# A change to a kernel

A Trainium2 kernel in raw Bass. Each change is traced through the code before it is run; then its result is given, and at the end why.

## The inputs

From the reference program:

~~~python
kernel_name = 'mk_adaln_d2_jaxref_r4_410e2c'
~~~

The reference program's inputs, by name, type and shape:

~~~text
L0_attn_x: float32 [8, 512, 256]
L0_attn_W_qkv: float32 [768, 256]
L0_attn_b_qkv: float32 [768]
L0_attn_W_out: float32 [256, 256]
L0_attn_b_out: float32 [256]
L0_ffn_cn_w1: float32 [256, 256]
L0_ffn_cn_b1: float32 [256]
L0_ffn_cn_w2: float32 [256, 128]
L0_ffn_cn_b2: float32 [128]
L0_ffn_cn_w3: float32 [128, 64]
L0_ffn_cn_b3: float32 [64]
L0_ffn_cn_w4: float32 [64, 1]
L0_ffn_cn_b4: float32 [1]
L0_ffn_gc_w1: float32 [256, 128]
L0_ffn_gc_b1: float32 [128]
L0_ffn_gc_w2: float32 [128, 64]
L0_ffn_gc_b2: float32 [64]
L0_ffn_gc_w3: float32 [64, 1]
L0_ffn_gc_b3: float32 [1]
L0_ffn_adaptive_range: float32 [1]
L0_c: float32 [8, 256]
L0_wmod: float32 [256, 1536]
L1_attn_W_qkv: float32 [3072, 256]
L1_attn_W_out: float32 [256, 512]
L1_ffn_gate_w: float32 [8, 256]
L1_ffn_w1: float32 [8, 256, 1024]
L1_ffn_w2: float32 [8, 1024, 256]
L1_c: float32 [8, 256]
L1_wmod: float32 [256, 1536]
~~~

## The kernel

This version passes the check below. Parts that the changes do not touch are left out, as marked.

~~~python
# ... lines 1 to 8 stand in the diff
P = 128
B, T, D = 8, 512, 256
NT = T // P
KC = D // P
EPS = 1e-5
H0, HD0, LB = 16, 16, 64
NBLK = T // LB
NR = P // 32
H1, HD1 = 8, 64
NHP = H1 // 2
CH1 = H1 * HD1
NU = NHP * NT
# ... lines 21 to 27 stand in the diff
NMOD = 6 * KC
ROWS = [[GA], [GA, GB]]
GROUPS = [(0, 6), (6, 2)]
GROUP_ROWS = [slice(0, 6 * E), slice(64, 64 + 2 * E)]
# ... lines 32 to 39 left out
    for half in range(2):
# ... lines 41 to 50 left out
    for pair in range(NT // 2):
# ... lines 52 to 86 left out
        steps = [("weigh", b, n - 1)] if n >= 1 else []
# ... lines 88 to 104 left out
def tail_chunks(b):
    yield [("x1_load", b, 0)]
    for pair in range(NT // 2):
        yield [("out1", b, pair)]
    yield [("norm_t", b, 0)]
# ... lines 110 to 117 stand in the diff
        yield [("top", group, i)]
# ... lines 119 to 152 stand in the diff
    live = [[g, n, span, 0] for g, n, span in others]
    done = 0.0
    for free, weight, steps in main:
        order += steps
        done += weight
        for x in list(live):
            while x in live and free and x[3] / x[1] * x[2] * total < done:
                x[3] += 1
                chunk = next(x[0], None)
                if chunk is None:
                    live.remove(x)
                else:
                    order += chunk
    while live:
        for x in list(live):
            chunk = next(x[0], None)
            if chunk is None:
                live.remove(x)
            else:
                order += chunk
def late(n, chunks):
    for _ in range(n):
        yield []
    yield from chunks
def all_steps():
    order = [("mod_load", 0, 0), ("x0", 0, 0), ("mod_load", 1, 0), ("silu", 0, 0), ("w0_load", 0, 0), ("norm", 0, 0),
             ("cols", 0, 0), ("rows", 0, 0), ("setup0", 0, 0)]
    first = [c for c in block0_chunks(0)][4:]
    beside = [[("silu", 1, 0)], [("cols", 1, 0)], [("rows", 1, 0)], [("w1_load", 0, 0)]]
    for chunk in first:
# ... lines 183 to 212 stand in the diff
    if step in ("su", "turn"):
        return banks_of(n % NT)
    return PRODUCTS.get(step, 0)
def banks_of(t):
    return 1 if t < 2 else 2
def place_of(t, h):
# ... lines 219 to 235 stand in the diff
    def __call__(self, name, shape, dtype=F32):
        size = 2 if dtype == BF16 else 4
        for n in shape[1:]:
            size *= n
        t = self.nc.alloc_sbuf_tensor_at(name, shape, dtype, offset=self.at)
        self.at += (size + 31) // 32 * 32
        assert self.at <= self.end, (name, self.at, self.end)
        return t
class Norm:
    def __init__(self, sb, name):
        self.stats = sb(name + "_stats", [P, NT, 6])
        self.mv = sb(name + "_mv", [P, NT, 2])
        self.rstd = sb(name + "_rstd", [P, NT])
        self.xn = sb(name + "_xn", [P, NT, D])
class Constants:
    def __init__(self, sb):
        self.ident = sb("ident", [P, P])
        self.identb = sb("identb", [P, P], BF16)
        self.above = sb("above", [P, P], BF16)
# ... lines 255 to 260 stand in the diff
        self.ones = sb("ones", [3, P], BF16)
        self.power = sb("power", [P, NT])
class Modulation:
    def __init__(self, keep, sb, layer, w):
        n = f"m{layer}"
        self.w = w
        self.cols = keep(n + "cols", [P, B, NMOD])
        self.cT = sb(n + "cT", [P, KC, B])
        self.th = sb(n + "th", [P, KC, B])
        self.sil = sb(n + "sil", [P, KC, B])
        self.size = sb(n + "size", [P, B, NMOD])
        self.rows = sb(n + "rows", [B, len(ROWS[layer]) * D])
        self.rsize = sb(n + "rsize", [B, len(ROWS[layer]) * D])
# ... lines 274 to 283 left out
        self.w1 = sb("cw1", [P, KC, D])
        self.w2 = sb("cw2", [P, KC, P])
# ... lines 286 to 288 left out
        self.b1 = sb("cb1", [P, KC])
# ... lines 290 to 303 left out
        self.norm = Norm(sb, "n0")
# ... lines 305 to 321 left out
class Block1:
    def __init__(self, sb):
        self.wout = sb("wout1", [P, NHP, D])
        self.wgate = sb("wgate", [P, KC, E])
        self.x = sb("x1s", [P, NT, D])
        self.ga = sb("ga1", [P, D])
        self.norm = Norm(sb, "n1")
        self.tmp = self.norm.xn[:, 0:2, :]
        self.oT = sb("oT1", [P, NHP, T])
        self.hTt = sb("hT1t", [P, KC, T])
        self.pr = sb("pr1", [P, B, NT, E])
# ... lines 333 to 339 stand in the diff
        self.hT = sb("hT1", [P, KC, T])
        self.vc = sb("vc1", [P, NT, CH1])
        self.setup_at = sb.at
        self.qu, self.ku, self.vu = (sb(n + "1", [P, T]) for n in ("qu", "ku", "vu"))
        self.qc, self.kc = ([sb(f"{n}1{i}", [P, T]) for i in range(2)] for n in ("qc", "kc"))
        w = P * NT * (NT + 1) // 2
        self.look = sb("look", [P, 2, w])
        self.term = sb("term", [P, 2, w])
        self.th = [sb(f"th1{i}", [P, 2, T]) for i in range(2)]
        self.s = [sb(f"s1{i}", [P, 2, T]) for i in range(2)]
        self.pT = sb("pT1", [P, 2, T])
        self.mn = [sb(f"mn1{i}", [P, 2]) for i in range(2)]
# ... lines 352 to 380 stand in the diff
    "x0_in", "ga0_in", "x1_out", "stats", "mv", "rstd", "xn", "mx0", "exp0", "ri0", "x0_mid", "gf_base", "cycle",
    "h_next", "h_gated", "xf",
# ... lines 383 to 400 stand in the diff
        self.const = Constants(low)
        mod_keep = low
# ... lines 403 to 421 stand in the diff
    full, drained, banks = k.full, k.drained, k.banks
    te.wait_ge(s["const_pool"], N_POOL_CONST)
    te.wait_ge(s["const_dve"], 1)
    for step, b, n in k.order:
# ... lines 426 to 726 left out
        elif step == "probs":
            i, nth = at[step, b, n, 0]
            te.wait_ge(drained[i], nth - 1)
            te.wait_ge(s["probs_ready"], b + 1)
# ... lines 731 to 733 left out
        elif step == "pos":
# ... lines 735 to 738 left out
            for t in range(NT):
# ... lines 740 to 815 stand in the diff
    full, drained, banks = k.full, k.drained, k.banks
    scales = [HD1 ** -0.5, 1.0, 0.5, HD1 ** -0.5, -1.0]
    for step, b, n in k.order:
        if step == "silu":
            a.wait_ge(s[f"c_in{b}"], 16)
            a.activation(k.mod[b].th[:, :, :], k.mod[b].cT[:, :, :], ACT.Tanh, scale=0.5).then_inc(s["mod_th"], 1)
# ... lines 822 to 972 left out
        elif step == "sc":
            t, g = n % NT, b * NU + n
            w = (t + 1) * P
            for h in range(2):
                i, nth = at[step, b, n, h]
                a.wait_ge(drained[i], nth)
                a.activation(b1.s[g % 2][:, h, 0:w], b1.s[g % 2][:, h, 0:w], ACT.Exp, bias=b1.mn[g % 2][:, h:h + 1],
                             scale=-1.0, accum_out=b1.sums[g % 2][:, h:h + 1]).then_inc(s["exp"], 1)
        elif step == "o_out":
            a.wait_ge(s["attended"], b * NHP + n + 1)
            a.copy(b1.oT[:, n, :], banks[2][:, :]).then_inc(s["o"], 1)
        elif step == "feat_t":
            cols = k.mod[1].cols
            for c in range(KC):
                i, nth = at[step, b, n, c]
                a.wait_ge(full[i], nth)
                a.activation(b1.hTt[:, c, :], banks[i][:, :], ACT.Identity, bias=cols[:, b, SB + c:SB + c + 1],
                             scale=cols[:, b, CB + c:CB + c + 1]).then_inc(drained[i], 1)
        elif step == "gate":
            i, nth = at[step, b, n, 0]
# ... lines 993 to 1011 stand in the diff
def vector_engine(k):
    v, s, c_, b0, b1, ex, at = k.nc.vector, k.sem, k.const, k.b0, k.b1, k.ex, k.at
    full, drained, banks = k.full, k.drained, k.banks
# ... lines 1015 to 1020 stand in the diff
    def normalise(norm, x, stats, mv, rstd, xn, nth):
        for t in range(NT):
            v.bn_stats(norm.stats[:, t, :], x[:, t, :]).then_inc(stats, 1)
        v.wait_ge(stats, NT * nth)
        for t in range(NT):
            v.bn_aggr(norm.mv[:, t, :], norm.stats[:, t, :]).then_inc(mv, 1)
        v.wait_ge(rstd, 2 * nth)
# ... lines 1028 to 1034 stand in the diff
            v.wait_ge(s[f"c_in{b}"], 16)
            v.wait_ge(s["mod_th"], b + 1)
            v.scalar_tensor_tensor(out=mod.th[:, :, :], in0=mod.th[:, :, :], scalar=1.0, in1=mod.cT[:, :, :],
                                   op0=ALU.add, op1=ALU.mult).then_inc(s["mod_row"], 1)
            n_row += 1
            v.wait_ge(s["mod_row"], n_row)
            v.tensor_scalar(mod.sil[:, :, :], mod.th[:, :, :], 0.5, None, ALU.mult).then_inc(s["mod_sil"], 1)
        elif step == "cols":
            cols, size, done = k.mod[b].cols, k.mod[b].size, s["mod_col"]
# ... lines 1044 to 1263 left out
        elif step == "out1":
# ... lines 1265 to 1273 left out
            v.tensor_tensor(b1.tmp, banks[i][:, :].rearrange("p (i n) -> p i n", i=2),
                            b1.ga[:, :].unsqueeze(1).to_broadcast([P, 2, D]), ALU.mult).then_inc(drained[i], 1)
            v.wait_ge(drained[i], nth)
            xt = b1.x[:, 2 * n:2 * n + 2, :]
            v.tensor_tensor(xt, xt, b1.tmp, ALU.add).then_inc(s["x2_mid"], 1)
# ... lines 1279 to 1281 left out
        elif step == "gate":
            i, nth = at[step, b, n, 0]
            view = banks[i][:, 0:NT * E].rearrange("p (t e) -> p t e", e=E)
            v.wait_ge(full[i], nth)
            v.tensor_reduce(b1.pm[:, :, 0], view, AX.X, ALU.max).then_inc(s["gate_step"], 1)
# ... lines 1287 to 1293 stand in the diff
            v.wait_ge(s["gate_step"], 3 * b + 2)
# ... lines 1295 to 1313 stand in the diff
            v.max(top, src).then_inc(s["top"], 1)
# ... lines 1315 to 1321 stand in the diff
            v.tensor_tensor_scan(rows, left, left, 0.0, ALU.add, ALU.max).then_inc(s["rank"], 1)
            v.wait_ge(s["rank"], 4 * b + 2)
            v.tensor_tensor(rows, rows, left, ALU.mult).then_inc(s["rank"], 1)
            v.wait_ge(s["rank"], 4 * b + 3)
            v.tensor_scalar(rows, rows, -1.0, None, ALU.add).then_inc(s["rank"], 1)
        elif step == "pos":
            first, nb = GROUPS[b]
            i, nth = at[step, b, n, 0]
# ... lines 1330 to 1423 stand in the diff
    done = s["const_pool"]
    def select(out, compare, fill, base, step, n, mult, nth):
        g.wait_ge(done, nth)
        g.affine_select(out=out, in_=out, compare_op=compare, fill=fill, base=base, pattern=[[step, n]],
                        channel_multiplier=mult).then_inc(done, 1)
    g.memset(c_.ident[:, :], 0.0).then_inc(done, 1)
    select(c_.ident[:, :], ALU.not_equal, 1.0, 0, -1, P, 1, 1)
    g.memset(c_.above[:, :], 0.0).then_inc(done, 1)
    select(c_.above[:, :], ALU.is_ge, BIG, 0, -1, P, 1, 3)
    g.memset(c_.fold[:, :], 0.0).then_inc(done, 1)
# ... lines 1434 to 1444 stand in the diff
    def inverse_root(norm, mv, rstd, nth):
        g.wait_ge(mv, NT * nth)
        g.tensor_scalar(norm.rstd[:, :], norm.mv[:, :, 1], EPS, None, ALU.add).then_inc(rstd, 1)
        g.wait_ge(rstd, 2 * nth - 1)
        g.tensor_tensor(norm.rstd[:, :], norm.rstd[:, :], c_.power[:, :], ALU.pow).then_inc(rstd, 1)
    for step, b, n in k.order:
# ... lines 1451 to 1471 left out
        elif step == "term":
# ... lines 1473 to 1477 left out
            g.affine_select(out=diagonal, in_=diagonal, compare_op=ALU.is_ge, fill=0.0, base=0,
                            pattern=[[0, 2], [1, P]], channel_multiplier=-1).then_inc(s["look_ready"], 1)
        elif step == "weigh":
            u = b * NU + n
            w = (n % NT + 1) * P
            g.wait_ge(s["inverse"], u + 1)
# ... lines 1484 to 1515 stand in the diff
                         ).then_inc(s[f"c_in{b}"], 16)
# ... lines 1517 to 1537 left out
        elif step == "fin0":
# ... lines 1539 to 1541 left out
            sp.dma_start(rows_of("x1", b), b0.x[:, :, :]).then_inc(s["x1_out"], 16)
        elif step == "x1_load":
            sp.wait_ge(s["x1_out"], 16 * (b + 1))
            if b == 0:
                sp.wait_ge(s["rows_out1"], 16)
            else:
                sp.wait_ge(s["x2_out"], 16 * b)
                sp.wait_ge(s["xn_t"], NT * b)
            sp.dma_start(b1.x[:, :, :], rows_of("x1", b)).then_inc(s["x1_in"], 16)
# ... lines 1551 to 1613 stand in the diff
    scalar_engine(k)
# ... lines 1615 to 1634 left out
~~~

## The check

Each version is built for the chip and then run in the instruction-level simulator with its race detector on. The run must end, and the outputs must be finite and agree with the reference within bounds. A version can fail by a data race, a semaphore race, a deadlock, NaN or inf, wrong values, a read of memory that it has not written, or a refusal by the build. The simulator fills memory that was never written with NaN and refuses most reads of bytes that still belong to an earlier tile.

## Change 1, to the kernel above

~~~diff
--- before.py
+++ after.py
@@ -1,8 +1,10 @@
+from itertools import chain
 import concourse.bass as bass
 from concourse import mybir
 F32 = mybir.dt.float32
 BF16 = mybir.dt.bfloat16
 I32 = mybir.dt.int32
+U32 = mybir.dt.uint32
 ALU = mybir.AluOpType
 ACT = mybir.ActivationFunctionType
 AX = mybir.AxisListType
@@ -21,7 +23,8 @@
 E, F = 8, 1024
 FC = F // P
 CAP = 2 * T // E
-NG = 2 * E
+NQ = B // 2
+FIRST = 4
 BIG = 1e30
 CYCLES = 3
 SA, CA, GA, SB, CB, GB = (KC * i for i in range(6))
@@ -110,8 +113,11 @@
     yield []
     yield [("feat_t", b, 0)]
     yield [("gate", b, 0)]
+    yield []
+    yield [("softmax", b, 0)]
+    yield []
     yield [("probs", b, 0)]
-NTAIL = 8
+NTAIL = 10
 def choose_chunks(group):
     yield []
     for i in range(CAP // 8):
@@ -119,34 +125,47 @@
     yield [("rank", group, 0)]
     yield [("pos", group, 0)]
 NCHOOSE = 19
-def experts_chunks(pair, first):
-    yield [("e_load", pair, 0), ("pick", pair, 0)]
-    if first:
-        yield [("e_weights", pair, 1)]
-    yield [("gather", pair, 0), ("turn_e", pair, 0), ("pick", pair, 1)]
-    for u in range(NG):
-        yield [("hidden", pair, u)]
-        steps = []
-        if u == 2:
-            steps.append(("split", pair, 1))
-        if u == E + 2 and pair + 1 < B // 2:
-            steps.append(("split", pair + 1, 0))
-        if u + 1 < NG:
-            steps.append(("gather", pair, u + 1))
-        yield steps
-        steps = []
-        if u > 0:
-            steps.append(("scatter", pair, u - 1))
-        if u + 1 < NG:
-            steps.append(("turn_e", pair, u + 1))
-        if u + 2 < NG:
-            steps.append(("pick", pair, u + 2))
-        if u - 1 == E - 1:
-            steps.append(("store", pair, 0))
-        yield steps
-        yield [("output", pair, u)]
-    yield [("scatter", pair, NG - 1), ("store", pair, 1)]
-NMOE = 66
+def expert_units():
+    units = []
+    for n in range(E + FIRST):
+        e = n % E
+        if n < FIRST:
+            pairs = range(NQ - 1)
+        elif n < E:
+            pairs = range(NQ)
+        else:
+            pairs = [NQ - 1]
+        units += [(e, q, n) for q in pairs]
+    return units
+UNITS = expert_units()
+NUNIT = len(UNITS)
+LAST_OF = [max(m for m in range(NUNIT) if UNITS[m][2] == n) for n in range(E + FIRST)]
+NBUF = 3
+FIRST_LATE = min(m for m in range(NUNIT) if UNITS[m][1] == NQ - 1)
+def experts_chunks(m):
+    if m == 0:
+        yield [("gb_load", 0, 0)] + [("weights", n, 0) for n in range(NBUF)] + [("pick", 0, 0)]
+        yield [("index", 0, 0), ("fetch", 0, 0), ("pick", 1, 0)]
+        yield [("index", 1, 0), ("fetch", 1, 0), ("pick", 2, 0)]
+        yield []
+        yield []
+        yield [("turn_x", 0, 0)]
+    steps = []
+    if m + 2 < NUNIT:
+        steps += [("index", m + 2, 0), ("fetch", m + 2, 0)]
+    if m + 3 < NUNIT:
+        steps += [("pick", m + 3, 0)]
+    yield steps + [("hidden", m, 0)]
+    yield [("hidden", m, 1)]
+    if m + 1 < NUNIT:
+        yield [("turn_x", m + 1, 0)]
+    yield [("hidden", m, 2)]
+    yield [("hidden", m, 3)]
+    for i in range(2):
+        yield [("output", m, i)]
+    n = UNITS[m][2]
+    if m == LAST_OF[n] and n + NBUF < E + FIRST:
+        yield [("weights", n + NBUF, 0)]
 def interleave(order, main, *others):
     main = list(main)
     total = sum(weight for _, weight, _ in main)
@@ -183,30 +202,29 @@
         order += chunk
         if beside:
             order += beside.pop(0)
+    beside_last = 6
     for b in range(B):
         others = []
         if b + 1 < B:
             others.append((block0_chunks(b + 1), N0, 0.9))
-        if b:
+        else:
+            chunks = [c for m in range(beside_last) for c in experts_chunks(m)]
+            others.append((iter([[]] * 4 + chunks), 4 + len(chunks), 1.0))
+        if b == B - 2:
+            others.append((chain(late(6, tail_chunks(b - 1)), choose_chunks(0)), 6 + NTAIL + NCHOOSE, 0.95))
+        elif b:
             others.append((late(6, tail_chunks(b - 1)), 6 + NTAIL, 0.6))
-        if b == B - 1:
-            order += [("e_weights", 0, 0), ("e_first", 0, 0)]
-            others.append((iter([[], [], [], [("split", 0, 0)]]), 4, 0.2))
-            others.append((choose_chunks(0), NCHOOSE, 0.9))
         interleave(order, attention_chunks(b), *others)
-    def last_choice():
-        yield from tail_chunks(B - 1)
-        yield from choose_chunks(1)
-    order.append(("e_begin", 0, 0))
-    interleave(order, ((True, 1.0, c) for c in experts_chunks(0, True)), (last_choice(), NTAIL + NCHOOSE, 0.6))
-    for pair in range(1, B // 2):
-        for chunk in experts_chunks(pair, False):
+    main = [(True, 1.0, c) for m in range(beside_last, FIRST_LATE - 3) for c in experts_chunks(m)]
+    interleave(order, main, (chain(tail_chunks(B - 1), choose_chunks(1)), NTAIL + NCHOOSE, 0.8))
+    for m in range(FIRST_LATE - 3, NUNIT):
+        for chunk in experts_chunks(m):
             order += chunk
     return order
 PRODUCTS = {"feat": KC, "kq": 2, "v": 1, "sc0": 1, "tp0": 1, "pv0": 1, "fold0": 1, "out0": 1, "gc": 1, "cn1": KC,
             "cn2": 1, "cn3": 1, "cn4": 1, "fin0": NT // 2, "vc": 1, "proj": 1, "look": 2, "term": 2, "sc": 2,
-            "out1": 1, "feat_t": KC, "gate": 1, "probs": 1, "pos": 1, "gather": 1, "turn_e": 1,
-            "hidden": 2, "output": 1, "cols": 1}
+            "out1": 1, "feat_t": KC, "gate": 1, "probs": 1, "pos": 1, "index": 1, "turn_x": 1, "hidden": 1,
+            "output": 1, "cols": 1}
 def products(step, b, n):
     if step == "rows":
         return len(ROWS[b])
@@ -219,17 +237,15 @@
     return (0, h * (t + 1) * P) if t < 2 else (h, 0)
 def psum_places(order):
     at, had = {}, [0] * 8
-    turn = {}
-    experts = False
+    turn = -1
+    banks = (0, 1, 3, 4, 5, 6, 7)
     for step, b, n in order:
-        experts = experts or step == "e_begin"
         for i in range(products(step, b, n)):
-            banks = (4, 5, 6, 7) if experts else (0, 1, 3, 4, 5, 6, 7)
-            turn[banks] = turn.get(banks, -1) + 1
-            bank = banks[turn[banks] % len(banks)]
+            turn += 1
+            bank = banks[turn % len(banks)]
             had[bank] += 1
             at[step, b, n, i] = bank, had[bank]
-    return at, had
+    return at
 class Arena:
     def __init__(self, nc, at, end):
         self.nc, self.at, self.end = nc, (at + 31) // 32 * 32, end
@@ -255,6 +271,8 @@
         self.fold = sb("fold", [P, LB])
         self.iota_i = sb("iota_i", [P, P], I32)
         self.iota = sb("iota", [P, P])
+        self.tok_i = sb("tok_i", [P, 1], I32)
+        self.tile_i = sb("tile_i", [P, NT], I32)
         self.parity = sb("parity", [P, 2])
         self.group = sb("group", [P, P // HD0])
         self.sign = sb("sign", [P, 1])
@@ -333,7 +351,10 @@
         self.pm = sb("pm1", [P, NT, 3])
         self.rows = sb("rows", [96 + E, T])
         self.prT = self.rows[96:96 + E, :]
+        self.left = sb("left", [GROUP_ROWS[1].stop, T])
         self.top = sb("top8", [GROUP_ROWS[1].stop, 8])
+        self.rest = sb("rest", [P, NT, E])
+        self.sel = sb("sel", [P, B, NT, E, 5], BF16)
         self.pos = sb("pos", [P, NT, B * E])
         self.attention_at = sb.at
         self.wqkv = sb("wqkv1", [P, KC, 6 * CH1])
@@ -352,29 +373,18 @@
         self.sums = [sb(f"sums{i}", [P, 2]) for i in range(2)]
         self.ri = [sb(f"ri1{i}", [P, 2]) for i in range(2)]
 class Experts:
-    def __init__(self, early, late):
-        self.w1, self.w2 = [], []
-        self.n_early = (early.end - early.at - 3 * 4 * NT * D) // (4 * (KC * F + FC * D))
-        for e in range(E):
-            sb = early if e < self.n_early else late
-            self.w1.append(sb(f"ew1{e}", [P, KC, F]))
-            self.w2.append(sb(f"ew2{e}", [P, FC, D]))
-        sb = late
-        places = (early, late)
-        self.gb = [early(f"gbe{i}", [P, D]) for i in range(2)]
-        self.tokens = [place(f"tokens{i}", [P, 3, NT, D], BF16) for i, place in enumerate(places)]
-        self.probs = [place(f"probs{i}", [P, 3, NT, E], BF16) for i, place in enumerate(places)]
-        self.rest = early("rest", [P, NT, E])
-        self.left = early("left", [GROUP_ROWS[1].stop, T])
-        self.stage = early("stage", [P, NT, D])
-        self.x = sb("xe", [P, NT, D])
-        self.pick = [sb(f"pick{i}", [P, NT, P], BF16) for i in range(2)]
-        self.gate = [sb(f"gate{i}", [P, 1]) for i in range(2)]
-        self.spread = [sb(f"spread{i}", [P, T], BF16) for i in range(2)]
-        self.h2parts = [sb(f"h2p{i}", [P, 3, D], BF16) for i in range(2)]
-        self.xin = [sb(f"xin{i}", [P, KC, P]) for i in range(2)]
-        self.h1 = [sb(f"h1{i}", [P, FC, P]) for i in range(2)]
-        self.h2 = [place(f"h2{i}", [P, D]) for i, place in enumerate(places)]
+    def __init__(self, sb):
+        self.w1 = [sb(f"ew1{i}", [P, KC, F]) for i in range(NBUF)]
+        self.w2 = [sb(f"ew2{i}", [P, FC, D]) for i in range(NBUF)]
+        self.gb = sb("gbe", [P, B, D])
+        self.pick = [sb(f"pick{i}", [P, 2, NT, P], BF16) for i in range(2)]
+        self.rows = [sb(f"xrows{i}", [P, D]) for i in range(4)]
+        self.xin = [sb(f"xin{i}", [P, KC, 2, P]) for i in range(2)]
+        self.h1 = sb("h1", [P, FC, 2 * P])
+        self.y = [sb(f"y{i}", [P, D]) for i in range(3)]
+        self.gate = sb("gates", [P, NUNIT, 2])
+        self.index = sb("indices", [P, NUNIT, 2], U32)
+        self.token = sb("token", [P, 2])
 SEMAPHORES = [
     "const_pool", "const_dve", "w0_in", "w1_in", "setup_dve", "setup_pool",
     "c_in0", "c_in1", "wm_in0", "wm_in1", "mod_th", "mod_sil", "mod_col", "mod_row", "rows_out0", "rows_out1",
@@ -383,18 +393,17 @@
     "look_half", "look_ready", "th", "exp", "inverse", "weighted", "attended", "o",
     "x1_in", "ga1_in", "x2_mid", "x2_out", "xn_out", "stats_t", "mv_t", "rstd_t", "xn_t", "gate_step", "gate_exp",
     "probs_ready", "rows_in", "top", "left", "rank",
-    "xn_in", "gb_in", "x2_in", "split", "picked", "xin_ready", "gate_ready", "spread_ready", "h1_ready", "h2_ready",
-    "parts", "scattered", "y_temp", "y", "out_done",
+    "gb_in", "sel", "picked", "token", "fetched0", "fetched1", "fetched2", "fetched3", "added",
 ]
 class Kit:
     def __init__(self, nc, d):
         self.nc, self.d = nc, d
         self.order = all_steps()
-        self.at, self.had = psum_places(self.order)
+        self.at = psum_places(self.order)
         self.sem = {n: nc.alloc_semaphore(n) for n in SEMAPHORES}
         self.full = [nc.alloc_semaphore(f"full{i}") for i in range(8)]
         self.drained = [nc.alloc_semaphore(f"drained{i}") for i in range(8)]
-        self.expert_in = [nc.alloc_semaphore(f"expert{e}_in") for e in range(E)]
+        self.weights_in = [nc.alloc_semaphore(f"weights_in{i}") for i in range(NBUF)]
         self.banks = [nc.alloc_psum_tensor(f"bank{i}", [P, 512], F32) for i in range(8)]
         end = nc.sbuf_usable_end
         low = Arena(nc, nc.sbuf_base, end)
@@ -403,19 +412,18 @@
         keep_at = low.at
         low.at += 2 * 4 * B * NMOD
         self.b1 = Block1(low)
-        low.at += 4 * T * 2
         middle = low.at
         self.b0 = Block0(low)
         keep = Arena(nc, keep_at, end)
         setup = Arena(nc, self.b1.setup_at, middle)
         self.mod = [Modulation(keep, setup, layer, self.b1.wqkv[:, :, layer * 6 * D:(layer + 1) * 6 * D])
                     for layer in range(2)]
-        self.ex = Experts(Arena(nc, middle, end), Arena(nc, self.b1.attention_at, middle))
+        self.ex = Experts(Arena(nc, middle, end))
 def off(j):
     return P * j * (j + 1) // 2
 def toff(j):
     return P * (j * NT - j * (j - 1) // 2)
-N_POOL_CONST = 16
+N_POOL_CONST = 18
 HALVES = (slice(0, HD1), slice(HD1, 2 * HD1))
 def tensor_engine(k):
     te, s, c_, b0, b1, ex, at = k.nc.tensor, k.sem, k.const, k.b0, k.b1, k.ex, k.at
@@ -740,76 +748,54 @@
                 mm = te.transpose(banks[i][:, t * w:(t + 1) * w], b1.rows[rows, t * P:(t + 1) * P],
                                   c_.ident[rows, rows])
             mm.then_inc(full[i], 1)
-        elif step == "e_begin":
-            te.wait_ge(s["o"], B * NHP)
-            for i in (0, 1, 3):
-                te.wait_ge(drained[i], k.had[i])
-        elif step == "gather":
-            g = b * NG + n
-            which, e = n // E, n % E
-            i, nth = at[step, b, n, 0]
-            te.wait_ge(drained[i], nth - 1)
-            te.wait_ge(s["picked"], NT * (g + 1))
-            if e == 0:
-                te.wait_ge(s["split"], 8 * (2 * b + which + 1))
-            tokens, probs, pick = ex.tokens[which], ex.probs[which], ex.pick[n % 2]
-            for c in range(KC):
+        elif step == "index":
+            e, q, _ = UNITS[b]
+            i, nth = at[step, b, n, 0]
+            te.wait_ge(drained[i], nth - 1)
+            te.wait_ge(s["picked"], 2 * NT * (b + 1))
+            for h in range(2):
+                if b < NQ - 1 or b == FIRST_LATE:
+                    te.wait_ge(s["sel"], 4 * (2 * q + h + 1))
                 for t in range(NT):
-                    for part in range(3):
-                        te.matmul(banks[i][:, c * P:(c + 1) * P], tokens[:, part, t, c * P:(c + 1) * P], pick[:, t, :],
-                                  start=(t == 0 and part == 0), stop=(t == NT - 1 and part == 2))
-            for t in range(NT):
-                mm = te.matmul(banks[i][:, D:D + 3], pick[:, t, :], probs[:, :, t, e], start=(t == 0),
-                               stop=(t == NT - 1))
-            mm.then_inc(full[i], 1)
-        elif step == "turn_e":
-            g = b * NG + n
-            i, nth = at[step, b, n, 0]
-            te.wait_ge(drained[i], nth - 1)
-            te.wait_ge(s["picked"], NT * (g + 1))
-            for t in range(NT):
-                mm = te.matmul(banks[i][:, t * P:(t + 1) * P], ex.pick[n % 2][:, t, :], c_.identb[:, :], start=True,
-                               stop=True)
+                    mm = te.matmul(banks[i][:, 5 * h:5 * h + 5], ex.pick[b % 2][:, h, t, :],
+                                   b1.sel[:, 2 * q + h, t, e, :], start=(t == 0), stop=(t == NT - 1))
+            mm.then_inc(full[i], 1)
+        elif step == "turn_x":
+            i, nth = at[step, b, n, 0]
+            te.wait_ge(drained[i], nth - 1)
+            for h in range(2):
+                w = 2 * b + h
+                te.wait_ge(s[f"fetched{w % 4}"], 16 * (w // 4 + 1))
+                for c in range(KC):
+                    mm = te.transpose(banks[i][:, (2 * c + h) * P:(2 * c + h + 1) * P],
+                                      ex.rows[w % 4][:, c * P:(c + 1) * P], c_.ident[:, :])
             mm.then_inc(full[i], 1)
         elif step == "hidden":
-            g, e = b * NG + n, n % E
-            if b == 0 and n < E:
-                te.wait_ge(k.expert_in[e], 32)
-            te.wait_ge(s["xin_ready"], KC * (g + 1))
-            for half in range(2):
-                i, nth = at[step, b, n, half]
-                te.wait_ge(drained[i], nth - 1)
-                for q in range(FC // 2):
-                    f = half * (FC // 2) + q
-                    for kk in range(KC):
-                        mm = te.matmul(banks[i][:, q * P:(q + 1) * P], ex.w1[e][:, kk, f * P:(f + 1) * P],
-                                       ex.xin[n % 2][:, kk, :], start=(kk == 0), stop=(kk == KC - 1))
-                mm.then_inc(full[i], 1)
+            load = UNITS[b][2]
+            w1, xin = ex.w1[load % NBUF], ex.xin[b % 2]
+            if n == 0:
+                te.wait_ge(k.weights_in[load % NBUF], 32 * (load // NBUF + 1))
+                i, nth = at["turn_x", b, 0, 0]
+                te.wait_ge(drained[i], nth)
+            i, nth = at[step, b, n, 0]
+            te.wait_ge(drained[i], nth - 1)
+            for f in range(2):
+                for kk in range(KC):
+                    mm = te.matmul(banks[i][:, f * 2 * P:(f + 1) * 2 * P], w1[:, kk, (2 * n + f) * P:(2 * n + f + 1) * P],
+                                   xin[:, kk, :, :].rearrange("p h s -> p (h s)"), start=(kk == 0),
+                                   stop=(kk == KC - 1))
+            mm.then_inc(full[i], 1)
         elif step == "output":
-            g, e = b * NG + n, n % E
+            w2 = ex.w2[UNITS[b][2] % NBUF]
             i, nth = at[step, b, n, 0]
             te.wait_ge(drained[i], nth - 1)
             for f in range(FC):
-                if f % (FC // 2) == 0:
-                    j, ready = at["hidden", b, n, f // (FC // 2)]
+                if n == 0 and f % 2 == 0:
+                    j, ready = at["hidden", b, f // 2, 0]
                     te.wait_ge(drained[j], ready)
-                mm = te.matmul(banks[i][:, 0:D], ex.h1[n % 2][:, f, :], ex.w2[e][:, f, :], start=(f == 0),
+                mm = te.matmul(banks[i][:, 0:D], ex.h1[:, f, n * P:(n + 1) * P], w2[:, f, :], start=(f == 0),
                                stop=(f == FC - 1))
             mm.then_inc(full[i], 1)
-        elif step == "scatter":
-            g, e, which = b * NG + n, n % E, n // E
-            te.wait_ge(s["parts"], 4 * (g + 1))
-            i, nth = at["turn_e", b, n, 0]
-            te.wait_ge(drained[i], nth)
-            if e == 0 and b > 0:
-                te.wait_ge(s["y_temp"], 2 * (2 * (b - 1) + which + 1))
-            for t in range(NT):
-                acc = banks[2 * which + t // 2]
-                for part in range(3):
-                    mm = te.matmul(acc[:, t % 2 * D:(t % 2 + 1) * D], ex.spread[n % 2][:, t * P:(t + 1) * P],
-                                   ex.h2parts[n % 2][:, part, :], start=(e == 0 and t % 2 == 0 and part == 0),
-                                   stop=(e == E - 1 and t % 2 == 1 and part == 2), skip_group_check=True)
-            mm.then_inc(s["scattered"], 1)
 N_W0 = 21
 def scalar_engine(k):
     a, s, b0, b1, ex, at = k.nc.scalar, k.sem, k.b0, k.b1, k.ex, k.at
@@ -993,19 +979,9 @@
             a.wait_ge(drained[i], nth)
             a.activation(b1.pr[:, b, :, :], b1.pr[:, b, :, :], ACT.Exp).then_inc(s["gate_exp"], 1)
         elif step == "hidden":
-            for half in range(2):
-                i, nth = at[step, b, n, half]
-                a.wait_ge(full[i], nth)
-                a.activation(ex.h1[n % 2][:, half * (FC // 2):(half + 1) * (FC // 2), :],
-                             banks[i][:, :].rearrange("p (f s) -> p f s", s=P), ACT.Gelu).then_inc(drained[i], 1)
-        elif step == "output":
-            g = b * NG + n
             i, nth = at[step, b, n, 0]
             a.wait_ge(full[i], nth)
-            a.wait_ge(s["gate_ready"], g + 1)
-            if g >= 2:
-                a.wait_ge(s["parts"], 4 * (g - 1))
-            a.activation(ex.h2[n % 2][:, :], banks[i][:, 0:D], ACT.Copy, scale=ex.gate[n % 2][:, 0:1]
+            a.activation(ex.h1[:, 2 * n:2 * n + 2, :], banks[i][:, :].rearrange("p (f s) -> p f s", f=2), ACT.Gelu
                          ).then_inc(drained[i], 1)
 N_SETUP = 14
 N_COLS = 10
@@ -1015,6 +991,9 @@
     v.wait_ge(s["const_pool"], N_POOL_CONST)
     v.tensor_copy(c_.identb[:, :], c_.ident[:, :])
     v.tensor_copy(c_.iota[:, :], c_.iota_i[:, :])
+    for b in range(B):
+        v.tensor_copy(b1.sel[:, b, :, :, 3], c_.tok_i[:, 0:1].unsqueeze(2).to_broadcast([P, NT, E]))
+        v.tensor_copy(b1.sel[:, b, :, :, 4], c_.tile_i[:, :].unsqueeze(2).to_broadcast([P, NT, E]))
     v.tensor_reduce(c_.parity[:, :], c_.group[:, :].rearrange("p (g a) -> p a g", a=2), AX.X, ALU.add
                     ).then_inc(s["const_dve"], 1)
     v.wait_ge(s["const_dve"], 1)
@@ -1028,7 +1007,7 @@
         for t in range(NT):
             v.tensor_scalar(norm.xn[:, t, :], x[:, t, :], norm.mv[:, t, 0:1], norm.rstd[:, t:t + 1], ALU.subtract,
                             ALU.mult).then_inc(xn, 1)
-    n_setup, n_col, n_row, n_rank, n_split = 0, 0, 0, 0, 0
+    n_setup, n_col, n_row = 0, 0, 0
     for step, b, n in k.order:
         if step == "silu":
             mod = k.mod[b]
@@ -1287,7 +1266,7 @@
             v.wait_ge(s["gate_step"], 3 * b + 1)
             v.tensor_tensor(b1.pr[:, b, :, :], view, b1.pm[:, :, 0:1].to_broadcast([P, NT, E]), ALU.subtract
                             ).then_inc(drained[i], 1)
-        elif step == "probs":
+        elif step == "softmax":
             pr = b1.pr[:, b, :, :]
             v.wait_ge(s["gate_exp"], b + 1)
             v.tensor_reduce(b1.pm[:, :, 1], pr, AX.X, ALU.add).then_inc(s["gate_step"], 1)
@@ -1295,19 +1274,17 @@
             v.reciprocal(b1.pm[:, :, 2], b1.pm[:, :, 1]).then_inc(s["gate_step"], 1)
             v.wait_ge(s["gate_step"], 3 * b + 3)
             v.tensor_tensor(pr, pr, b1.pm[:, :, 2:3].to_broadcast([P, NT, E]), ALU.mult).then_inc(s["probs_ready"], 1)
+        elif step == "probs":
             i, nth = at[step, b, n, 0]
             v.wait_ge(full[i], nth)
             if b > 0:
                 v.wait_ge(s["rows_in"], 16 * b)
             v.tensor_copy(b1.prT, banks[i][0:E, :]).then_inc(drained[i], 1)
         elif step == "top":
-            rows, left, top = b1.rows[GROUP_ROWS[b], :], ex.left[GROUP_ROWS[b], :], b1.top[GROUP_ROWS[b], :]
+            rows, left, top = b1.rows[GROUP_ROWS[b], :], b1.left[GROUP_ROWS[b], :], b1.top[GROUP_ROWS[b], :]
             g = b * (CAP // 8) + n
             if n == 0:
                 v.wait_ge(s["rows_in"], 16 * (GROUPS[b][0] + GROUPS[b][1]))
-            if g == 0:
-                i, nth = at["feat", B - 1, 2, KC - 1]
-                v.wait_ge(full[i], nth)
             src = left if n else rows
             if g > 0:
                 v.wait_ge(s["left"], g)
@@ -1315,7 +1292,7 @@
             v.wait_ge(s["top"], g + 1)
             v.match_replace(left, top, src, -1.0).then_inc(s["left"], 1)
         elif step == "rank":
-            rows, left = b1.rows[GROUP_ROWS[b], :], ex.left[GROUP_ROWS[b], :]
+            rows, left = b1.rows[GROUP_ROWS[b], :], b1.left[GROUP_ROWS[b], :]
             v.wait_ge(s["left"], (b + 1) * (CAP // 8))
             v.tensor_scalar(left, left, 0.0, None, ALU.is_lt).then_inc(s["rank"], 1)
             v.wait_ge(s["rank"], 4 * b + 1)
@@ -1330,94 +1307,54 @@
             v.wait_ge(full[i], nth)
             v.tensor_copy(b1.pos[:, :, first * E:(first + nb) * E],
                           banks[i][:, 0:NT * nb * E].rearrange("p (t n) -> p t n", t=NT)).then_inc(drained[i], 1)
-        elif step == "e_begin":
-            v.wait_ge(s["o"], B * NHP)
-        elif step == "split":
-            batch = 2 * b + n
-            v.wait_ge(s["xn_in"], 16 * (batch + 1))
-            v.wait_ge(s["probs_ready"], batch + 1)
-            if batch >= 2:
-                i, nth = at["gather", b - 1, n * E + E - 1, 0]
+        elif step == "pick":
+            e, q, _ = UNITS[b]
+            if b == 0:
+                i, nth = at["feat", B - 1, 2, KC - 1]
                 v.wait_ge(full[i], nth)
-            rest = ex.rest
-            for parts, start, left in ((ex.tokens[n], ex.stage, ex.stage), (ex.probs[n], b1.pr[:, batch, :, :], rest)):
-                for h in range(2):
-                    src = start if h == 0 else left
-                    v.tensor_copy(parts[:, h, :, :], src[:, :, :]).then_inc(s["split"], 1)
-                    n_split += 1
-                    v.wait_ge(s["split"], n_split)
-                    out = parts[:, 2, :, :] if h else left[:, :, :]
-                    v.tensor_tensor(out, src[:, :, :], parts[:, h, :, :], ALU.subtract).then_inc(s["split"], 1)
-                    n_split += 1
-                    v.wait_ge(s["split"], n_split)
-            assert n_split == 8 * (batch + 1)
-        elif step == "pick":
-            g = b * NG + n
-            which, e = n // E, n % E
-            batch = 2 * b + which
-            if b == 0 or (b == 3 and e == 0):
-                group = 0 if batch < GROUPS[1][0] else 1
-                i, nth = at["pos", group, 0, 0]
+                v.wait_ge(s["x1_out"], 16 * B)
+            if b in (0, FIRST_LATE):
+                i, nth = at["pos", 0 if b == 0 else 1, 0, 0]
                 v.wait_ge(drained[i], nth)
-            if g >= 2:
-                i, nth = at["turn_e", (g - 2) // NG, (g - 2) % NG, 0]
+            if b >= 2:
+                i, nth = at["index", b - 2, 0, 0]
                 v.wait_ge(full[i], nth)
-            for t in range(NT):
-                v.tensor_scalar(ex.pick[n % 2][:, t, :], c_.iota[:, :],
-                                b1.pos[:, t, batch * E + e:batch * E + e + 1], None, ALU.is_equal
-                                ).then_inc(s["picked"], 1)
-        elif step == "gather":
-            g = b * NG + n
-            batch = 2 * b + n // E
+            for h in range(2):
+                for t in range(NT):
+                    col = (2 * q + h) * E + e
+                    v.tensor_scalar(ex.pick[b % 2][:, h, t, :], c_.iota[:, :], b1.pos[:, t, col:col + 1], None,
+                                    ALU.is_equal).then_inc(s["picked"], 1)
+        elif step == "index":
+            i, nth = at[step, b, n, 0]
+            v.wait_ge(full[i], nth)
+            view = banks[i][:, 0:10].rearrange("p (h a) -> p h a", h=2)
+            v.tensor_reduce(ex.gate[:, b, :], view[:, :, 0:3], AX.X, ALU.add)
+            v.tensor_reduce(ex.token[:, :], view[:, :, 3:5], AX.X, ALU.add).then_inc(s["token"], 1)
+            v.wait_ge(s["token"], b + 1)
+            v.tensor_copy(ex.index[:, b, :], ex.token[:, :]).then_inc(drained[i], 1)
+        elif step == "turn_x":
+            q = UNITS[b][1]
             cols = k.mod[1].cols
             i, nth = at[step, b, n, 0]
             v.wait_ge(full[i], nth)
-            if g >= 2:
-                j, old = at["hidden", (g - 2) // NG, (g - 2) % NG, 1]
-                v.wait_ge(full[j], old)
-            for c in range(KC):
-                v.tensor_scalar(ex.xin[n % 2][:, c, :], banks[i][:, c * P:(c + 1) * P],
-                                cols[:, batch, CB + c:CB + c + 1], cols[:, batch, SB + c:SB + c + 1], ALU.mult,
-                                ALU.add).then_inc(s["xin_ready"], 1)
-            if g >= 2:
-                j, old = at["output", (g - 2) // NG, (g - 2) % NG, 0]
-                v.wait_ge(drained[j], old)
-            v.tensor_reduce(ex.gate[n % 2][:, :], banks[i][:, D:D + 3], AX.X, ALU.add).then_inc(s["gate_ready"], 1)
-            v.wait_ge(s["gate_ready"], g + 1)
-            v.engine_nop().then_inc(drained[i], 1)
-        elif step == "turn_e":
-            g = b * NG + n
+            for h in range(2):
+                for c in range(KC):
+                    batch = 2 * q + h
+                    done = v.tensor_scalar(ex.xin[b % 2][:, c, h, :], banks[i][:, (2 * c + h) * P:(2 * c + h + 1) * P],
+                                           cols[:, batch, CB + c:CB + c + 1], cols[:, batch, SB + c:SB + c + 1],
+                                           ALU.mult, ALU.add)
+            done.then_inc(drained[i], 1)
+        elif step == "output":
+            q = UNITS[b][1]
+            w = 2 * b + n
+            if w == 0:
+                v.wait_ge(s["gb_in"], 16 * B)
+            if w >= 3:
+                v.wait_ge(s["added"], 16 * (w - 2))
             i, nth = at[step, b, n, 0]
             v.wait_ge(full[i], nth)
-            if g >= 2:
-                v.wait_ge(s["scattered"], g - 1)
-            v.tensor_copy(ex.spread[n % 2][:, :], banks[i][:, :]).then_inc(drained[i], 1)
-        elif step == "output" and b == B // 2 - 1 and n == NG - 1:
-            g = b * NG + n
-            h2, parts = ex.h2[n % 2], ex.h2parts[n % 2]
-            i, nth = at[step, b, n, 0]
-            v.wait_ge(drained[i], nth)
-            v.wait_ge(s["scattered"], g - 1)
-            v.wait_ge(s["parts"], 4 * g)
-            for h in range(2):
-                v.tensor_copy(parts[:, h, :], h2[:, :]).then_inc(s["parts"], 1)
-                v.wait_ge(s["parts"], 4 * g + 2 * h + 1)
-                v.tensor_tensor(parts[:, 2, :] if h else h2[:, :], h2[:, :], parts[:, h, :], ALU.subtract
-                                ).then_inc(s["parts"], 1)
-                v.wait_ge(s["parts"], 4 * g + 2 * h + 2)
-        elif step == "store":
-            batch = 2 * b + n
-            v.wait_ge(s["scattered"], b * NG + n * E + E)
-            v.wait_ge(s["gb_in"], 16 * (batch + 1))
-            v.wait_ge(s["x2_in"], 16 * (batch + 1))
-            v.wait_ge(s["split"], n_split)
-            gb = ex.gb[n][:, :].unsqueeze(1).to_broadcast([P, 2, D])
-            for j in range(2):
-                v.tensor_tensor(ex.stage[:, 2 * j:2 * j + 2, :],
-                                banks[2 * n + j][:, :].rearrange("p (i n) -> p i n", i=2), gb, ALU.mult
-                                ).then_inc(s["y_temp"], 1)
-            v.wait_ge(s["y_temp"], 2 * (batch + 1))
-            v.tensor_tensor(ex.x[:, :, :], ex.x[:, :, :], ex.stage[:, :, :], ALU.add).then_inc(s["y"], 1)
+            v.scalar_tensor_tensor(out=ex.y[w % 3][:, :], in0=banks[i][:, 0:D], scalar=ex.gate[:, b, n:n + 1],
+                                   in1=ex.gb[:, 2 * q + n, :], op0=ALU.mult, op1=ALU.mult).then_inc(drained[i], 1)
 def pool_engine(k):
     g, s, c_, b0, b1, ex, at = k.nc.gpsimd, k.sem, k.const, k.b0, k.b1, k.ex, k.at
     full, drained = k.full, k.drained
@@ -1434,11 +1371,13 @@
     select(c_.fold[:, :], ALU.not_equal, 1.0, 0, -1, LB, 1, 5)
     select(c_.fold[:, :], ALU.not_equal, 1.0, -LB, -1, LB, 1, 6)
     g.iota(c_.iota_i[:, :], pattern=[[1, P]], base=0, channel_multiplier=0).then_inc(done, 1)
+    g.iota(c_.tok_i[:, :], pattern=[[0, 1]], base=0, channel_multiplier=1).then_inc(done, 1)
+    g.iota(c_.tile_i[:, :], pattern=[[P, NT]], base=0, channel_multiplier=0).then_inc(done, 1)
     g.memset(c_.group[:, :], float(HD0) ** -0.5).then_inc(done, 1)
-    select(c_.group[:, :], ALU.is_ge, 0.0, 0, -HD0, P // HD0, 1, 9)
-    select(c_.group[:, :], ALU.is_ge, 0.0, HD0 - 1, HD0, P // HD0, -1, 10)
+    select(c_.group[:, :], ALU.is_ge, 0.0, 0, -HD0, P // HD0, 1, 11)
+    select(c_.group[:, :], ALU.is_ge, 0.0, HD0 - 1, HD0, P // HD0, -1, 12)
     g.memset(c_.sign[:, :], 1.0).then_inc(done, 1)
-    select(c_.sign[:, :], ALU.is_ge, -1.0, P // 2 - 1, 0, 1, -1, 12)
+    select(c_.sign[:, :], ALU.is_ge, -1.0, P // 2 - 1, 0, 1, -1, 14)
     g.memset(c_.ones[:, :], 1.0).then_inc(done, 1)
     g.memset(c_.power[:, :], -0.5).then_inc(done, 2)
     g.wait_ge(done, N_POOL_CONST)
@@ -1484,32 +1423,46 @@
             for h in range(2):
                 part = b1.s[u % 2][:, h, 0:w]
                 g.tensor_scalar(part, part, b1.ri[u % 2][:, h:h + 1], None, ALU.mult).then_inc(s["weighted"], 1)
-        elif step == "e_begin":
-            g.wait_ge(s["o"], B * NHP)
-        elif step == "output" and not (b == B // 2 - 1 and n == NG - 1):
-            u = b * NG + n
-            h2, parts = ex.h2[n % 2], ex.h2parts[n % 2]
-            i, nth = at[step, b, n, 0]
+        elif step == "softmax":
+            pr, sel = b1.pr[:, b, :, :], b1.sel[:, b, :, :, :]
+            done = s["sel"]
+            g.wait_ge(s["probs_ready"], b + 1)
+            g.tensor_copy(sel[:, :, :, 0], pr).then_inc(done, 1)
+            g.wait_ge(done, 4 * b + 1)
+            g.tensor_tensor(b1.rest[:, :, :], pr, sel[:, :, :, 0], ALU.subtract).then_inc(done, 1)
+            g.wait_ge(done, 4 * b + 2)
+            g.tensor_copy(sel[:, :, :, 1], b1.rest[:, :, :]).then_inc(done, 1)
+            g.wait_ge(done, 4 * b + 3)
+            g.tensor_tensor(sel[:, :, :, 2], b1.rest[:, :, :], sel[:, :, :, 1], ALU.subtract).then_inc(done, 1)
+        elif step == "fetch":
+            q = UNITS[b][1]
+            i, nth = at["index", b, 0, 0]
             g.wait_ge(drained[i], nth)
-            if u >= 2:
-                g.wait_ge(s["scattered"], u - 1)
-            for h in range(2):
-                g.tensor_copy(parts[:, h, :], h2[:, :]).then_inc(s["parts"], 1)
-                g.wait_ge(s["parts"], 4 * u + 2 * h + 1)
-                g.tensor_tensor(parts[:, 2, :] if h else h2[:, :], h2[:, :], parts[:, h, :], ALU.subtract
-                                ).then_inc(s["parts"], 1)
-                g.wait_ge(s["parts"], 4 * u + 2 * h + 2)
+            for h in range(2):
+                w = 2 * b + h
+                if w < 2 * FIRST_LATE + 2:
+                    g.wait_ge(s["xn_out"], 16 * (2 * q + h + 1))
+                if w >= 4:
+                    i, nth = at["turn_x", (w - 4) // 2, 0, 0]
+                    g.wait_ge(full[i], nth)
+                g.indirect_dma_start(out=ex.rows[w % 4][:, :], out_offset=None, in_=k.d[f"xn{2 * q + h}"],
+                                     in_offset=bass.IndirectOffsetOnAxis(ap=ex.index[:, b, h:h + 1], axis=0)
+                                     ).then_inc(s[f"fetched{w % 4}"], 16)
+        elif step == "output":
+            q = UNITS[b][1]
+            w = 2 * b + n
+            i, nth = at[step, b, n, 0]
+            g.wait_ge(drained[i], nth)
+            g.wait_ge(s["x2_out"], 16 * (2 * q + n + 1))
+            if w >= 1:
+                g.wait_ge(s["added"], 16 * w)
+            g.indirect_dma_start(out=k.d["out"], out_offset=bass.IndirectOffsetOnAxis(ap=ex.index[:, b, n:n + 1], axis=0),
+                                 in_=ex.y[w % 3][:, :], in_offset=None, element_offset=(2 * q + n) * T * D, compute_op=ALU.add).then_inc(s["added"], 16)
 def sync_engine(k):
     sp, s, d, b0, b1, ex, at = k.nc.sync, k.sem, k.d, k.b0, k.b1, k.ex, k.at
     full, drained = k.full, k.drained
     def rows_of(name, b):
-        return d[name][b].rearrange("(t p) n -> p t n", p=P)
-    def load_weights(experts):
-        for e in experts:
-            sp.dma_start(ex.w1[e][:, :, :], d["L1_ffn_w1"][e].rearrange("(k p) n -> p k n", p=P)
-                         ).then_inc(k.expert_in[e], 16)
-            sp.dma_start(ex.w2[e][:, :, :], d["L1_ffn_w2"][e].rearrange("(k p) n -> p k n", p=P)
-                         ).then_inc(k.expert_in[e], 16)
+        return d[name][b * T:(b + 1) * T, :].rearrange("(t p) n -> p t n", p=P)
     for step, b, n in k.order:
         if step == "mod_load":
             sp.dma_start(k.mod[b].cT[:, :, :], d[f"cT{b}"].rearrange("(k p) b -> p k b", p=P)
@@ -1551,63 +1504,37 @@
             sp.dma_start(b1.ga[:, :], d["rows1"][b, 0:D].partition_broadcast(P)).then_inc(s["ga1_in"], 16)
         elif step == "norm_t":
             sp.wait_ge(s["x2_mid"], 2 * (b + 1))
-            sp.dma_start(rows_of("x2", b), b1.x[:, :, :]).then_inc(s["x2_out"], 16)
+            sp.dma_start(rows_of("out", b), b1.x[:, :, :]).then_inc(s["x2_out"], 16)
             sp.wait_ge(s["xn_t"], NT * (b + 1))
-            sp.dma_start(rows_of("xn", b), b1.norm.xn[:, :, :]).then_inc(s["xn_out"], 16)
+            sp.dma_start(d[f"xn{b}"].rearrange("(t p) n -> p t n", p=P), b1.norm.xn[:, :, :]).then_inc(s["xn_out"], 16)
         elif step == "probs":
             i, nth = at[step, b, n, 0]
             sp.wait_ge(drained[i], nth)
             group = 0 if b < GROUPS[1][0] else 1
             row = GROUP_ROWS[group].start + (b - GROUPS[group][0]) * E
             sp.dma_start(b1.rows[row:row + E, :], b1.prT).then_inc(s["rows_in"], 16)
-        elif step == "e_weights" and n == 0:
+        elif step == "gb_load":
             i, nth = at["feat", B - 1, 2, KC - 1]
             sp.wait_ge(full[i], nth)
             sp.wait_ge(s["x1_out"], 16 * B)
-            sp.wait_ge(s["xn"], 3 * NT * B)
-            load_weights(range(ex.n_early))
-        elif step == "e_first":
-            sp.wait_ge(s["xn_out"], 16)
-            sp.dma_start(ex.stage[:, :, :], rows_of("xn", 0)).then_inc(s["xn_in"], 16)
-        elif step == "e_begin":
-            sp.wait_ge(s["o"], B * NHP)
-        elif step == "e_weights":
-            load_weights(range(ex.n_early, E))
-        elif step == "e_load":
-            first = 2 * b
-            if b == 0:
-                sp.wait_ge(s["split"], 8)
-                sp.wait_ge(s["xn_out"], 32)
-                sp.dma_start(ex.stage[:, :, :], rows_of("xn", 1)).then_inc(s["xn_in"], 16)
-                sp.wait_ge(s["x2_out"], 16)
-                sp.dma_start(ex.x[:, :, :], rows_of("x2", 0)).then_inc(s["x2_in"], 16)
-                sp.dma_start(ex.gb[0][:, :], d["rows1"][0, D:2 * D].partition_broadcast(P)).then_inc(s["gb_in"], 16)
-            else:
-                sp.wait_ge(s["y"], first)
-                sp.wait_ge(s["split"], 8 * (first + 1))
-                sp.dma_start(ex.stage[:, :, :], rows_of("xn", first + 1)).then_inc(s["xn_in"], 16)
-                sp.wait_ge(s["out_done"], 16 * first)
-                sp.dma_start(ex.x[:, :, :], rows_of("x2", first)).then_inc(s["x2_in"], 16)
-                sp.dma_start(ex.gb[0][:, :], d["rows1"][first, D:2 * D].partition_broadcast(P)
+            for batch in range(B):
+                sp.dma_start(ex.gb[:, batch, :], d["rows1"][batch, D:2 * D].partition_broadcast(P)
                              ).then_inc(s["gb_in"], 16)
-        elif step == "store":
-            batch = 2 * b + n
-            sp.wait_ge(s["y"], batch + 1)
-            sp.dma_start(rows_of("out", batch), ex.x[:, :, :]).then_inc(s["out_done"], 16)
-            if n == 0:
-                if batch + 2 < B:
-                    sp.wait_ge(s["xn_out"], 16 * (batch + 3))
-                    sp.dma_start(ex.stage[:, :, :], rows_of("xn", batch + 2)).then_inc(s["xn_in"], 16)
-                sp.wait_ge(s["out_done"], 16 * (batch + 1))
-                sp.wait_ge(s["x2_out"], 16 * (batch + 2))
-                sp.dma_start(ex.x[:, :, :], rows_of("x2", batch + 1)).then_inc(s["x2_in"], 16)
-                sp.dma_start(ex.gb[1][:, :], d["rows1"][batch + 1, D:2 * D].partition_broadcast(P)
-                             ).then_inc(s["gb_in"], 16)
-    sp.wait_ge(s["out_done"], 16 * B)
+        elif step == "weights":
+            if b >= NBUF:
+                i, nth = at["output", LAST_OF[b - NBUF], 1, 0]
+                sp.wait_ge(full[i], nth)
+            e, i = b % E, b % NBUF
+            sp.dma_start(ex.w1[i][:, :, :], d["L1_ffn_w1"][e].rearrange("(k p) n -> p k n", p=P)
+                         ).then_inc(k.weights_in[i], 16)
+            sp.dma_start(ex.w2[i][:, :, :], d["L1_ffn_w2"][e].rearrange("(k p) n -> p k n", p=P)
+                         ).then_inc(k.weights_in[i], 16)
+    sp.wait_ge(s["x2_out"], 16 * B)
+    sp.wait_ge(s["added"], 16 * 2 * NUNIT)
 def program(nc, d):
-    for name, shape in [("rows0", [B, D]), ("rows1", [B, 2 * D]), ("x1", [B, T, D]), ("x2", [B, T, D]),
-                        ("xn", [B, T, D])]:
+    for name, shape in [("rows0", [B, D]), ("rows1", [B, 2 * D]), ("x1", [B * T, D])] + [(f"xn{b}", [T, D]) for b in range(B)]:
         d[name] = nc.dram_tensor(name + "_scratch", shape, F32, kind="Internal").ap()
+    d["out"], d["L0_attn_x"] = (d[name].rearrange("b t n -> (b t) n") for name in ("out", "L0_attn_x"))
     k = Kit(nc, d)
     sync_engine(k)
     pool_engine(k)
~~~

### Trace

1. The diff in order.
   - Imports, `U32`; `NQ=4`, `FIRST=4`.
   - Tail chunks gain `softmax` (NTAIL 10).
   - `expert_units` replaces pair-wise experts; new interleaving.
   - PRODUCTS: `index`, `turn_x`, `hidden`, `output` take one bank each; seven banks (all but 2) rotate throughout.
   - Constants `tok_i`, `tile_i`; Block1 gains `left`, `rest`, `sel`.
   - Experts moves wholly past `middle`.
   - PE, ACT, DVE, Pool and SP expert steps are rewritten. Tokens are fetched by indirect DMA and results added into `out` by indirect DMA.
   - Scratch tensors become `xn{b}` and flat `x1`; x2 goes straight to `out`.

2. Units. n=0..3 give 3 each (m=0..11), n=4..7 give 4 each (12..27), n=8..11 give one each (28..31). NUNIT=32, FIRST_LATE=15. Every expert/pair combination occurs once: e=0..3 with q=3 comes at n=8..11.

3. Is the Pool constant count right? ident 1,2; above 3,4; fold 5,6,7; iotas 8,9,10; group memset 11, selects waiting 11 and 12; sign memset 14, select waiting 14; ones 16; power adds 2, so 18. It equals `N_POOL_CONST`.

4. Space, in bytes.
   - Constants 2752, kept columns 768.
   - Block1: through `pr` 26848, pm 64, rows 2048, left 2048, top 32, rest 128, sel 2560, pos 1024, wqkv 24576, hT 4096, vc 8192, qu/ku/vu 6144, qc/kc 8192, look and term 20480, th 8192, s 8192, pT 4096, small ones 192: 127104.
   - `middle` is base+130624.
   - Experts: weights 49152, gb 8192, pick 4096, rows 4096, xin 4096, h1 8192, y 3072, gate+index 512, token 32: 81440.
   - The end is base+212064 against 212992 if the usable size is 208 KiB. That fits by 928 less the base. The printed lines do not give `sbuf_base`; it is a narrow point, not a finding.

5. Are `sel` contents exact and written? DVE writes columns 3 and 4 (0..127 and 0,128,256,384, all exact in bf16) before the `const_dve` increment that PE waits for. Pool writes columns 0..2 with waits 4b+1..4b+3. PE `index` waits `4 * (2 * q + h + 1)` at m=0,1,2 and 15, the first uses of each q. `rest` reuse by batch b+1 comes after a wait of 4b+5, which needs the last read of batch b.

6. Choosing. Group 0 (batches 0..5) runs after tail 5, beside attention 6. `top` waits rows_in 96. `left` now lies in Block1, so the removed Block0 wait is not needed. Tail 6 comes later on the DVE queue and writes rows 64 and up. Group 1 ends before unit 12; `pick 15` is emitted in chunk 12 and waits for pos group 1. No wait points forward in the order.

7. Block0 memory reuse. SP `gb_load` waits the last `feat` full and x1_out 128; DVE `pick 0` waits the same. The dropped `xn` wait is implied, as `feat` transposes that xn. ACT, Pool and PE writes or reads in the area chain from these.

8. `index`: PE writes columns 0:5 and 5:10; the second group's start clears bits but not finished data, as the Trainium skill states for PSUM. DVE reduces gate and token, waits `token` b+1, then copies to U32 and increments drained. Does the next unit's reduce overwrite `token` early? `index 1` follows `index 0` and `pick 1` on the same DVE. The skill calls the Vector queue strict FIFO, so `picked` of `pick 1` covers the copy of `index 0`; PE `index 1` waits for it, and DVE waits full of `index 1` before the reduce. The overwrite follows the read.

9. `pick[b%2]` waits for full of index b-2; PE waits 8(b+1).

10. Fetch: w=0..3 fill four rows; w=4 waits full of turn_x 0, emitted before fetch 2. The last, w=63, waits turn_x 29. Each `fetched` semaphore has one DMA in flight: w=4 waits for 32. xn_out is waited through w<32, covering batch 7 at m=15.

11. `turn_x` fills exactly 512 columns. DVE writes `xin[b%2]` with no explicit wait on hidden b-2. PE issued turn_x b after hidden b-2, and matmuls complete in program order, so full of turn_x b closes that.

12. `hidden`: two 256-column groups make one bank; ACT writes `h1[2n:2n+2]`. For m=1, ACT waits for full of hidden 1, which PE issues after output(0,1), so the single `h1` is not overwritten early. `output` waits all four drains at n=0.

13. Weights: load 3 follows unit 2 (LAST_OF[0]) and SP waits its output 1 full. Load 11 follows unit 28. PE waits 32(load//3+1), and only one load per slot is in flight.

14. Output: w=3 waits added 16 before overwriting y[0]; Pool waits 16w before each add, so accumulating DMAs never overlap. The skill demands unique destinations within one DMA; the selected 128 tokens have distinct slots from the scan, so indices are unique. DMA add on Pool is the legal path. scalar_tensor_tensor has one PSUM tensor input.

15. DRAM `out`: is the x2 store ordered before the adds? Pool waits x2_out 16(batch+1), and x1_load serialises x2 stores. Adds for batches 0..5 may be in flight while SP stores batch 6 or 7. The actual rows are disjoint: `element_offset` is (2q+n)*T*D and indices stay below 512. Whether the detector takes the indirect destination as the whole flat tensor is not shown; the split of xn into eight tensors makes that the riskiest point. By real addresses there is no overlap.

16. Neighbours of the removed waits. `e_begin` guarded banks 0 to 3 and the late region; the experts now use neither bank 2 nor the late region, and each use of the seven rotating banks waits drained nth-1. The final SP waits cover x2_out and added 1024 = 16·64.

17. Weighing. No printed fault survives. The riskiest access is the scatter-add into `out` beside later x2 stores, closed by disjoint rows through `element_offset` plus the x2_out wait. Next is the narrow space total. The forecast is a pass, with a reported race on `out` as the main alternative.

Verdict before the run: it passes the check (chance of passing: 66 in 100).

### Result

The version passed the check. It also gave the right result on a Trainium2 chip.

## Why change 1 passed

A near version failed with a data race:

~~~text
RaceCondition: Single-core race (core 0)
READ(sel_78) without proper synchronization with prior op WRITE(sel_78) which is Pool instruction #796, but this READ is only synchronized with Pool instructions through #795.
Prior Instruction I-2222 :  PL TensorTensor wait:S[sel]>=31 out=[dt.bfloat16@sel_78_set+1122:[[1280, 128], [5, 32]]] in=[dt.float32@rest_77_set:[[32, 128], [1, 32]], dt.bfloat16@sel_78_set+1121:[[1280, 128], [5, 32]]] op=AluOpType.subtract  update:S[sel]++1
[cut]
~~~

From that version to this one:

~~~diff
--- before.py
+++ after.py
@@ -755,5 +755,5 @@
             te.wait_ge(s["picked"], 2 * NT * (b + 1))
             for h in range(2):
-                if e == 0:
+                if b < NQ - 1 or b == FIRST_LATE:
                     te.wait_ge(s["sel"], 4 * (2 * q + h + 1))
                 for t in range(NT):
~~~

The easiest place to break is the PE read of `b1.sel`, written by Pool in the `softmax` step. PE must be ordered after those writes; here it waits `te.wait_ge(s["sel"], 4 * (2 * q + h + 1))` before the first read of each pair's batches. `UNITS` starts with e=0 for q=0,1,2 (units 0, 1, 2). Pair q=3 is excluded from n<`FIRST` and first appears at unit 15 (`FIRST_LATE`), where e=4. Its e=0 unit is 28.

The condition `b < NQ - 1 or b == FIRST_LATE` waits at units 0, 1, 2 and 15, for 28 and 32 at the last. Later units of the pair follow on the same PE queue.

The near version's `e == 0` waits at 0, 1, 2 and 28, so unit 15 reads batches 6 and 7 with no `sel` wait of its own; the message shows only batch 7's last Pool write as unordered. The message fits: one batch of `sel` is 4·8·5 = 160 elements, so offset 1122 is batch 7, column 2. The writer waits for `sel` at 31 = 4·7+3 and makes the 32nd increment; PE was ordered only through the Pool instruction before it. The reader is not named; likely it is `index` of unit 15, h=1.

The deciding rule, from the message and the code, is that the first reader on PE must be ordered after the last Pool write, by a wait that covers it. The near version's behaviour on a chip: not run.

The trace in hindsight. The forecast was right. Step 5 decided it: it puts the `sel` waits at units 0, 1, 2 and 15, the first use of each pair, with step 2 supplying `FIRST_LATE` = 15. The last step ranks the scatter-add into `out` as riskiest, while the near version's run shows the `sel` wait as a real break point.

The result settles two doubts. The arena fits, with the counted end 928 bytes short of 208 KiB before the unprinted base. The detector reported no race on `out`, for the schedule run. Step 7 rests in part on left-out Block0 lines.

To carry over. When a wait is placed only at the first use of a group of data and the order of units is changed, list the first unit that reads each group and check that the condition is true at exactly those, not at a value such as e=0 that a reordered group reaches late.
